# A change to a kernel

A Trainium2 kernel in Tile. Each change is traced through the code before it is run; then its result is given, and at the end why.

## The kernel

This version passes the check below.

~~~python
import math
from functools import partial
from contextlib import ExitStack
import numpy as np
import concourse.bass as bass
import concourse.tile as tile
from concourse import mybir
from concourse.masks import make_identity
from concourse._compat import with_exitstack
F32 = mybir.dt.float32
BF16 = mybir.dt.bfloat16
U8 = mybir.dt.uint8
U32 = mybir.dt.uint32
I32 = mybir.dt.int32
AF = mybir.ActivationFunctionType
ALU = mybir.AluOpType
AX = mybir.AxisListType
PSUM = bass.MemoryType.PSUM
P = 128
EPS = 1e-5
NEG = -1e30
TAKEN = -3e38
MAGIC = 12582912.0
PI_IN = 3.1415925
C1 = 6.28125
C2 = 2.0 * math.pi - C1
NA, NCC = 16, 32
DC = 32
def bc(ap, axis, n):
    ap = ap.unsqueeze(axis)
    shape = list(ap.shape)
    shape[axis] = n
    return ap.broadcast_to(shape)
@with_exitstack
def tile_kernel(ctx: ExitStack, tc: tile.TileContext, a: dict, out: bass.AP):
    nc = tc.nc
    x, cx = a["x"], a["ctx_768"]
    B, T, D = x.shape
    G, DV = cx.shape[1:]
    H, DH = 4, 32
    KTOP = 32
    HID = a["L0_xattn_W1"].shape[1]
    NST = a["L0_xattn_A_re"].shape[1]
    NE, _, NI = a["L0_ffn_rt_gate"].shape
    NT, NG, DK = T // P, G // P, DV // 2
    ND, NH, NIC, NF = D // P, HID // P, NI // P, T // P
    NFFT = 2 * T
    SCALE = 1.0 / float(np.sqrt(np.float32(DH)))
    const = ctx.enter_context(tc.tile_pool(name="const", bufs=1))
    wpool = ctx.enter_context(tc.tile_pool(name="wpool", bufs=5))
    pa = ctx.enter_context(tc.tile_pool(name="pa", bufs=1))
    pk = ctx.enter_context(tc.tile_pool(name="pk", bufs=2))
    pr = ctx.enter_context(tc.tile_pool(name="pr", bufs=1))
    ps_sc = ctx.enter_context(tc.tile_pool(name="ps_sc", bufs=1, space=PSUM))
    ps_ac = ctx.enter_context(tc.tile_pool(name="ps_ac", bufs=1, space=PSUM))
    ps_mm = ctx.enter_context(tc.tile_pool(name="ps_mm", bufs=4, space=PSUM))
    ctx.enter_context(nc.allow_non_contiguous_dma(reason="small vectors"))
    V, S, GP, TE = nc.vector, nc.scalar, nc.gpsimd, nc.tensor
    def bank(name):
        return ps_mm.tile([P, 512], F32, tag="mm", name=name)
    ident = const.tile([P, P], F32, name="ident")
    make_identity(nc, ident)
    ones = const.tile([P, P], F32, name="ones")
    V.memset(ones, 1.0)
    ones16 = const.tile([P, P], BF16, name="ones16")
    V.memset(ones16, 1.0)
    mhalf = const.tile([P, NT], F32, name="mhalf")
    V.memset(mhalf, -0.5)
    alt = const.tile([P, 1], F32, name="alt")
    altrow = const.tile([1, P], F32, name="altrow")
    nc.sync.dma_start(altrow, a["alt"].rearrange("(o p) -> o p", o=1))
    nc.sync.dma_start(alt, a["alt"].rearrange("(p o) -> p o", o=1))
    def load_x(b):
        t = pk.tile([P, NT, D], F32, tag="x", name=f"x{b}")
        nc.sync.dma_start(t, x[b].rearrange("(c p) d -> p c d", p=P))
        return t
    def load_ctx(b):
        t = pa.tile([P, NG, DV], F32, tag="cx", name=f"cx{b}")
        nc.sync.dma_start(t, cx[b].rearrange("(c p) d -> p c d", p=P))
        m = pa.tile([P, G], U8, tag="vm8", name=f"vm8_{b}")
        nc.scalar.dma_start(m, a["mask_BxS2_bf1"][b : b + 1, :].broadcast_to([P, G]))
        return t, m
    x_next, ctx_next = load_x(0), load_ctx(0)
    wq = const.tile([P, ND, P], F32, name="wq")
    nc.sync.dma_start(wq, a["L0_xattn_Wq"].rearrange("(c p) n -> p c n", p=P))
    wk = const.tile([DK, 2, P], F32, name="wk")
    nc.sync.dma_start(wk, a["L0_xattn_Wk"].rearrange("(c p) n -> p c n", p=DK))
    wv = const.tile([DK, 2, D], F32, name="wv")
    nc.sync.dma_start(wv, a["L0_xattn_Wv"].rearrange("(c p) n -> p c n", p=DK))
    tm8 = const.tile([B * NT, P], U8, name="tm8")
    nc.sync.dma_start(tm8, a["mask_BxS_bf1"].rearrange("b (c p) -> (b c) p", p=P))
    tmf = const.tile([B * NT, P], F32, name="tmf")
    V.tensor_copy(tmf, tm8)
    tmask = const.tile([P, B * NT], F32, name="tmask")
    pt = bank("pt_tm")
    TE.transpose(pt[:, : B * NT], tmf, ident[: B * NT, : B * NT])
    V.tensor_copy(tmask, pt[:, : B * NT])
    ftab = const.tile([P, NF, 2, T], F32, name="ftab")
    wfi = const.tile([P, ND, 2 * D], F32, name="wfi")
    wfo = const.tile([P, ND, 2 * D], F32, name="wfo")
    rows = const.tile([P, 2 * D], F32, name="rows")
    gate = const.tile([P, ND, NE], F32, name="gate")
    gin = const.tile([P, D], F32, name="gin")
    bin_ = const.tile([P, D], F32, name="bin_")
    gout = const.tile([P, D], F32, name="gout")
    bout = const.tile([P, D], F32, name="bout")
    gff = const.tile([P, ND], F32, name="gff")
    bff = const.tile([P, ND], F32, name="bff")
    b1 = const.tile([P, NH], F32, name="b1")
    scal = const.tile([P, 3], F32, name="scal")
    iota8 = const.tile([P, NE], F32, name="iota8")
    kr = const.tile([P, NF, D], F32, name="kr")
    ki = const.tile([P, NF, D], F32, name="ki")
    kn = const.tile([1, D], F32, name="kn")
    def row(v, n):
        return v.rearrange("(o d) -> o d", o=1).broadcast_to([n, v.shape[0]])
    def ln_stats(src, name):
        st = pk.tile([P, NT, 6], F32, tag="lnst", name=f"st_{name}")
        mv = pk.tile([P, NT, 2], F32, tag="lnmv", name=f"mv_{name}")
        rs = pk.tile([P, NT], F32, tag="lnrs", name=f"rs_{name}")
        for t in range(NT):
            V.bn_stats(st[:, t, :], src[:, t, :])
            V.bn_aggr(mv[:, t, :], st[:, t, :])
        GP.tensor_scalar(rs, mv[:, :, 1], EPS, None, ALU.add)
        GP.tensor_tensor(rs, rs, mhalf, ALU.pow)
        return mv, rs
    def normalise(dst, src, mv, rs):
        for t in range(NT):
            V.tensor_scalar(dst[:, t, :], src[:, t, :], mv[:, t, 0:1], rs[:, t : t + 1],
                            ALU.subtract, ALU.mult)
    def transposed(src, tag, name, g=None, b=None):
        t_ = pr.tile([P, ND, T], F32, tag=tag, name=name)
        for c in range(ND):
            p_ = bank(f"{name}_p{c}")
            for t in range(NT):
                TE.transpose(p_[:, t * P : (t + 1) * P], src[:, t, c * P : (c + 1) * P], ident)
            if g is None:
                S.copy(t_[:, c, :], p_)
            else:
                S.activation(t_[:, c, :], p_, AF.Identity, bias=b[:, c : c + 1], scale=g[:, c : c + 1])
        return t_
    def setup():
        q = nc.scalar
        us = pr.tile([P, 8, D], F32, tag="yf", name="us")
        raws = pr.tile([P, 4, D], F32, tag="xe", name="raws")
        ats = pr.tile([P, 4, D], F32, tag="hT", name="ats")
        dds = pk.tile([P, 4, D], F32, tag="xr", name="dds")
        ld = us[:, 6, :]
        q.dma_start(ld, row(a["L0_xattn_log_dt"], P))
        for i, n in enumerate(("A_re", "A_im", "C_re", "C_im")):
            r = raws[:, i, :].rearrange("p (c h n) -> p c h n", c=ND, h=2)
            for h in range(2):
                q.dma_start(r[:, :, h, :], a["L0_xattn_" + n].rearrange("(c p) n -> p c n", p=P))
        q.dma_start(scal[:, 0:1], row(a["L0_xattn_mod_gate"], P))
        q.dma_start(scal[:, 1:2], row(a["g_xattn"], P))
        q.dma_start(scal[:, 2:3], row(a["g_ffn"], P))
        q.dma_start(wfi, a["L0_xattn_W_film_in"].rearrange("(c p) n -> p c n", p=P))
        q.dma_start(rows[0:1, :], row(a["L0_xattn_b_film_in"], 1))
        q.dma_start(rows[32:33, :], row(a["L0_xattn_b_film_out"], 1))
        q.dma_start(rows[64:65, :D], row(a["L0_xattn_b2"], 1))
        q.dma_start(gin, row(a["L0_xattn_g_norm_in"], P))
        q.dma_start(bin_, row(a["L0_xattn_b_norm_in"], P))
        nc.sync.dma_start(ftab, a["ftab"].rearrange("(c p) r f -> p c r f", p=P))
        q.dma_start(wfo, a["L0_xattn_W_film_out"].rearrange("(c p) n -> p c n", p=P))
        q.dma_start(gout, row(a["L0_xattn_g_norm_out"], P))
        q.dma_start(bout, row(a["L0_xattn_b_norm_out"], P))
        q.dma_start(gff, a["L0_xattn_g_ffn"].rearrange("(c p) -> p c", p=P))
        q.dma_start(bff, a["L0_xattn_b_ffn"].rearrange("(c p) -> p c", p=P))
        q.dma_start(b1, a["L0_xattn_b1"].rearrange("(c p) -> p c", p=P))
        q.dma_start(gate, a["L0_ffn_gate_w"].rearrange("(c p) e -> p c e", p=P))
        dskip = const.tile([1, D], F32, name="dskip")
        q.dma_start(dskip, row(a["L0_xattn_D_skip"], 1))
        yield
        io = const.tile([P, NCC], I32, name="io")
        GP.iota(io, pattern=[[1, NCC]], base=0, channel_multiplier=0)
        ioc = const.tile([P, NCC], F32, name="ioc")
        GP.tensor_copy(ioc, io)
        ioa = const.tile([P, NA], F32, name="ioa")
        GP.tensor_scalar(ioa, ioc[:, :NA], float(NCC), None, ALU.mult)
        GP.tensor_copy(iota8, ioc[:, :NE])
        S.activation(scal[:, 1:3], scal[:, 1:3], AF.Tanh)
        for w in (wfi, wfo):
            GP.tensor_scalar(w, w, scal[:, 0:1], None, ALU.mult)
        for r0 in (0, 32):
            V.tensor_scalar(rows[r0 : r0 + 1, :D], rows[r0 : r0 + 1, :D],
                            scal[r0 : r0 + 1, 0:1], 1.0, ALU.mult, ALU.add)
            V.tensor_scalar(rows[r0 : r0 + 1, D:], rows[r0 : r0 + 1, D:],
                            scal[r0 : r0 + 1, 0:1], None, ALU.mult)
        for t_ in (gout, bout):
            GP.tensor_scalar(t_, t_, scal[:, 1:2], None, ALU.mult)
        yield
        kx, rx, px, dt = (us[:, i, :] for i in range(4))
        V.tensor_scalar(kx, ld, 1.0 / math.log(2.0), MAGIC, ALU.mult, ALU.add)
        V.tensor_scalar(kx, kx, MAGIC, None, ALU.subtract)
        V.tensor_scalar(kx, kx, -126.0, 127.0, ALU.max, ALU.min)
        V.scalar_tensor_tensor(rx, kx, -0.693359375, ld, ALU.mult, ALU.add)
        V.scalar_tensor_tensor(rx, kx, 2.12194440e-4, rx, ALU.mult, ALU.add)
        V.tensor_scalar(px, rx, 1.0 / 5040, None, ALU.mult)
        for k in (720, 120, 24, 6, 2, 1):
            V.scalar_tensor_tensor(px, px, 1.0 / k, rx, ALU.add, ALU.mult)
        two = us[:, 4, :]
        V.tensor_scalar(two.bitcast(I32), kx, 127.0, 8388608.0, ALU.add, ALU.mult)
        V.scalar_tensor_tensor(dt, px, 1.0, two, ALU.add, ALU.mult)
        yield
        at = {}
        for i, n in enumerate(("A_re", "A_im", "C_re", "C_im")):
            p_ = bank("p_" + n)
            for c in range(ND):
                TE.transpose(p_[:, c * P : (c + 1) * P],
                             raws[:, i, c * P : (c + 1) * P], ident)
            t_ = ats[:, i, :]
            S.copy(t_, p_[:, :D])
            at[n] = t_
        ar, ai, cr, ci = (at[n] for n in ("A_re", "A_im", "C_re", "C_im"))
        dr, di, uu, vv = (dds[:, i, :] for i in range(4))
        V.tensor_mul(dr, ar, dt)
        V.tensor_mul(di, ai, dt)
        def reduced(r, th, k):
            V.tensor_scalar(k, th, 1.0 / (2.0 * math.pi), MAGIC, ALU.mult, ALU.add)
            V.tensor_scalar(k, k, MAGIC, None, ALU.subtract)
            V.scalar_tensor_tensor(r, k, -C1, th, ALU.mult, ALU.add)
            V.scalar_tensor_tensor(r, k, -C2, r, ALU.mult, ALU.add)
            V.tensor_scalar(r, r, PI_IN, -PI_IN, ALU.min, ALU.max)
        def small(tag):
            return us[:, int(tag[1]), :]
        th, e1, w0 = small("u0"), small("u1"), small("u2")
        S.activation(th, dr, AF.Tanh, scale=0.5)
        V.tensor_scalar(w0, th, -1.0, 1.0, ALU.mult, ALU.add)
        V.reciprocal(w0, w0)
        V.scalar_tensor_tensor(e1, th, 2.0, w0, ALU.mult, ALU.mult)
        rd, sb, hs = small("u3"), small("u4"), small("u5")
        reduced(rd, di, w0)
        S.activation(sb, rd, AF.Sin)
        S.activation(hs, rd, AF.Sin, scale=0.5)
        V.scalar_tensor_tensor(hs, hs, -2.0, hs, ALU.mult, ALU.mult)
        er, ei = small("u2"), small("u0")
        V.scalar_tensor_tensor(er, hs, 1.0, e1, ALU.add, ALU.mult)
        V.tensor_add(er, er, hs)
        V.scalar_tensor_tensor(ei, e1, 1.0, sb, ALU.add, ALU.mult)
        xr, xi, w1 = small("u3"), small("u4"), small("u1")
        V.tensor_mul(xr, cr, er)
        V.tensor_mul(w1, ci, ei)
        V.tensor_sub(xr, xr, w1)
        V.tensor_mul(xi, cr, ei)
        V.tensor_mul(w1, ci, er)
        V.tensor_add(xi, xi, w1)
        a2, w2 = small("u5"), small("u2")
        V.tensor_mul(a2, ar, ar)
        V.tensor_mul(w2, ai, ai)
        V.tensor_add(a2, a2, w2)
        V.reciprocal(a2, a2)
        dcr, dci = small("u0"), small("u1")
        V.tensor_mul(dcr, xr, ar)
        V.tensor_mul(w2, xi, ai)
        V.tensor_add(dcr, dcr, w2)
        V.tensor_mul(dcr, dcr, a2)
        V.tensor_mul(dci, xi, ar)
        V.tensor_mul(w2, xr, ai)
        V.tensor_sub(dci, dci, w2)
        V.tensor_mul(dci, dci, a2)
        lo, hi = slice(0, NST), slice(NST, 2 * NST)
        V.tensor_scalar(uu[lo], dcr[lo], 2.0, None, ALU.mult)
        V.tensor_scalar(uu[hi], dci[hi], -2.0, None, ALU.mult)
        V.tensor_scalar(vv[lo], dci[lo], -2.0, None, ALU.mult)
        V.tensor_scalar(vv[hi], dcr[hi], -2.0, None, ALU.mult)
        yield
        ktime = pr.tile([P, NF, D], F32, tag="xm", name="ktime")
        for s in range(D // DC):
            ds = slice(s * DC, (s + 1) * DC)
            def big(pool, tag, n, name):
                return pool.tile([P, DC * n], F32, tag=tag, name=f"{name}{s}").rearrange(
                    "p (d n) -> p d n", n=n)
            ta, tk, tp = big(pk, "ga", NA, "ta"), big(pk, "sg", NA, "tk"), big(pk, "t2", NA, "tp")
            V.tensor_mul(ta, bc(di[:, ds], 2, NA), bc(ioa, 1, DC))
            reduced(ta, ta, tk)
            S.activation(tk, ta, AF.Sin, scale=0.5)
            S.activation(ta, ta, AF.Sin)
            V.scalar_tensor_tensor(tk, tk, -2.0, tk, ALU.mult, ALU.mult)
            V.scalar_tensor_tensor(tk, tk, 1.0, bc(uu[:, ds], 2, NA), ALU.add, ALU.mult)
            GP.tensor_mul(ta, ta, bc(vv[:, ds], 2, NA))
            V.tensor_add(tk, tk, ta)
            GP.tensor_mul(tp, bc(dr[:, ds], 2, NA), bc(ioa, 1, DC))
            S.activation(tp, tp, AF.Exp)
            V.tensor_mul(tp, tp, tk)
            qa, qk, qq = big(pr, "xe", NCC, "qa"), big(pr, "hT", NCC, "qk"), big(pk, "xr", NCC, "qq")
            V.tensor_mul(qa, bc(di[:, ds], 2, NCC), bc(ioc, 1, DC))
            reduced(qa, qa, qk)
            S.activation(qk[lo], qa[lo], AF.Sin, scale=0.5)
            S.activation(qk[hi], qa[hi], AF.Sin)
            V.scalar_tensor_tensor(qk[lo], qk[lo], -2.0, qk[lo], ALU.mult, ALU.mult)
            V.tensor_scalar(qk[lo], qk[lo], 1.0, None, ALU.add)
            GP.tensor_mul(qq, bc(dr[:, ds], 2, NCC), bc(ioc, 1, DC))
            S.activation(qq, qq, AF.Exp)
            V.tensor_mul(qq, qq, qk)
            pz = bank(f"pz{s}")
            for d in range(DC):
                TE.matmul(pz[:NCC, d * NA : (d + 1) * NA], qq[:, d, :], tp[:, d, :],
                          start=True, stop=True)
            z = pz[:NCC].rearrange("p (d t j) -> p j t d", t=NF, j=NA // NF)
            for j in range(NA // NF):
                S.copy(ktime[j * NCC : (j + 1) * NCC, :, ds], z[:, j])
            yield
        V.tensor_add(ktime[0:1, 0, :], ktime[0:1, 0, :], dskip)
        cf = const.tile([P, NF], F32, name="cf")
        V.memset(cf, 2.0 / NFFT)
        V.memset(cf[0:1, 0:1], 1.0 / NFFT)
        for f in range(NF):
            pf = bank(f"pf{f}")
            for r in range(2):
                for t in range(NF):
                    TE.matmul(pf[:, r * D : (r + 1) * D], ftab[:, t, r, f * P : (f + 1) * P],
                              ktime[:, t, :], start=(t == 0), stop=(t == NF - 1))
            V.tensor_scalar(kr[:, f, :], pf[:, :D], cf[:, f : f + 1], None, ALU.mult)
            V.tensor_scalar(ki[:, f, :], pf[:, D:], cf[:, f : f + 1], None, ALU.mult)
        pn = bank("pn_k")
        for t in range(NF):
            TE.matmul(pn[0:1, :D], alt, ktime[:, t, :], start=(t == 0), stop=(t == NF - 1))
        V.tensor_scalar(kn, pn[0:1, :D], 1.0 / NFFT, None, ALU.mult)
        yield
    class St:
        pass
    def attention(b, s):
        nonlocal x_next, ctx_next
        s.x = x_next
        cxt, vm = ctx_next
        cT = pa.tile([DK, 2, G], F32, tag="cT", name=f"cT{b}")
        for k in range(2):
            for q in range(G // 512):
                p_ = bank(f"pc{b}_{k}_{q}")
                for i in range(4):
                    TE.transpose(p_[:DK, i * P : (i + 1) * P],
                                 cxt[:, q * 4 + i, k * DK : (k + 1) * DK], ident)
                S.copy(cT[:, k, q * 512 : (q + 1) * 512], p_[:DK])
        kT = pk.tile([P, G], F32, tag="kT", name=f"kT{b}")
        for q in range(G // 512):
            p_ = bank(f"pk{b}_{q}")
            for k in range(2):
                TE.matmul(p_, wk[:, k, :], cT[:, k, q * 512 : (q + 1) * 512],
                          start=(k == 0), stop=(k == 1))
            S.copy(kT[:, q * 512 : (q + 1) * 512], p_)
        s.xt = pk.tile([P, NT, D], F32, tag="xt", name=f"xt{b}")
        mu = pk.tile([P, NT], F32, tag="mu", name=f"mu{b}")
        va = pk.tile([P, NT], F32, tag="va", name=f"va{b}")
        V.tensor_reduce(mu, s.x, AX.X, ALU.add)
        GP.tensor_scalar(mu, mu, 1.0 / D, None, ALU.mult)
        for t in range(NT):
            V.tensor_scalar(s.xt[:, t, :], s.x[:, t, :], mu[:, t : t + 1], None, ALU.subtract)
            sq = pk.tile([P, D], F32, tag="cn", name=f"sq{b}_{t}")
            S.activation(sq, s.xt[:, t, :], AF.Square, accum_out=va[:, t : t + 1])
        GP.tensor_scalar(va, va, 1.0 / D, EPS, ALU.mult, ALU.add)
        GP.tensor_tensor(va, va, mhalf, ALU.pow)
        for t in range(NT):
            V.tensor_scalar(s.xt[:, t, :], s.xt[:, t, :], va[:, t : t + 1], None, ALU.mult)
        xT = pa.tile([P, ND, T], F32, tag="xT", name=f"xT{b}")
        for c in range(ND):
            p_ = bank(f"px{b}_{c}")
            for t in range(NT):
                TE.transpose(p_[:, t * P : (t + 1) * P], s.xt[:, t, c * P : (c + 1) * P], ident)
            S.copy(xT[:, c, :], p_)
        qT = pk.tile([P, T], F32, tag="qT", name=f"qT{b}")
        p_ = bank(f"pq{b}")
        for c in range(ND):
            TE.matmul(p_, wq[:, c, :], xT[:, c, :], start=(c == 0), stop=(c == ND - 1))
        S.copy(qT, p_)
        mb = pa.tile([P, G], BF16, tag="mb", name=f"mb{b}")
        V.tensor_scalar(mb, vm, -NEG, NEG, ALU.mult, ALU.add)
        nv = pk.tile([P, 2], F32, tag="nv", name=f"nv{b}")
        V.tensor_reduce(nv[:, 0:1], vm, AX.X, ALU.max)
        V.reciprocal(nv[:, 1:2], nv[:, 0:1])
        tw = pk.tile([P, NT], F32, tag="tw", name=f"tw{b}")
        V.tensor_mul(nv[:, 0:1], nv[:, 0:1], nv[:, 1:2])
        V.tensor_scalar(tw, tmask[:, b * NT : (b + 1) * NT], nv[:, 0:1], 1.0 / H,
                        ALU.mult, ALU.mult)
        v = pa.tile([P, NG, D], F32, tag="v", name=f"v{b}")
        for g2 in range(NG // 2):
            p_ = bank(f"pv{b}_{g2}")
            for i in range(2):
                g = 2 * g2 + i
                for k in range(2):
                    TE.matmul(p_[:, i * D : (i + 1) * D], cT[:, k, g * P : (g + 1) * P], wv[:, k, :],
                              start=(k == 0), stop=(k == 1))
            S.copy(v[:, 2 * g2 : 2 * g2 + 2, :].rearrange("p g d -> p (g d)"), p_)
        if b + 1 < B:
            ctx_next = load_ctx(b + 1)
        s.ct = pk.tile([P, ND, T], F32, tag="ct", name=f"ct{b}", bufs=1)
        yield
        for t in range(NT):
            acc = pk.tile([P, G], F32, tag="acc", name=f"acc{b}_{t}")
            for h in range(H):
                hp = slice(h * DH, (h + 1) * DH)
                h1 = slice(h * DH, h * DH + 1)
                n = f"{b}_{t}_{h}"
                pS = ps_sc.tile([P, G], F32, tag="sc", name="pS" + n)
                for q in range(G // 512):
                    qs = slice(q * 512, (q + 1) * 512)
                    TE.matmul(pS[:, qs], qT[hp, t * P : (t + 1) * P], kT[hp, qs],
                              start=True, stop=False)
                    TE.matmul(pS[:, qs], ones16[h1, :], mb[h1, qs], start=False, stop=True)
                sc = pk.tile([P, G], F32, tag="s", name="sc" + n)
                S.copy(sc, pS)
                wk_ = pk.tile([P, G], F32, tag="w", name="wk" + n)
                top = pk.tile([P, KTOP], F32, tag="top", name="top" + n)
                sm = pk.tile([P, 4], F32, tag="sm", name="sm" + n)
                for r in range(KTOP // 8):
                    src = sc if r == 0 else wk_
                    V.max(top[:, r * 8 : r * 8 + 8], src)
                    if r == 0:
                        GP.tensor_scalar(sm[:, 0:1], top[:, 0:1], -SCALE, None, ALU.mult)
                    V.match_replace(wk_, top[:, r * 8 : r * 8 + 8], src, TAKEN)
                S.activation(top, top, AF.Exp, bias=sm[:, 0:1], scale=SCALE, accum_out=sm[:, 1:2])
                S.activation(sc, sc, AF.Exp, bias=sm[:, 0:1], scale=SCALE)
                S.activation(wk_, wk_, AF.Exp, bias=sm[:, 0:1], scale=SCALE)
                GP.tensor_sub(sc, sc, wk_)
                V.reciprocal(sm[:, 2:3], sm[:, 1:2])
                GP.tensor_mul(sm[:, 3:4], sm[:, 2:3], tw[:, t : t + 1])
                if h == 0:
                    V.tensor_scalar(acc, sc, sm[:, 3:4], None, ALU.mult)
                else:
                    V.scalar_tensor_tensor(acc, sc, sm[:, 3:4], acc, ALU.mult, ALU.add)
                yield
            aT = pa.tile([P, NG, P], F32, tag="aT", name=f"aT{b}_{t}")
            for q in range(NG // 4):
                p_ = bank(f"pa{b}_{t}_{q}")
                for i in range(4):
                    g = 4 * q + i
                    TE.transpose(p_[:, i * P : (i + 1) * P], acc[:, g * P : (g + 1) * P], ident)
                S.copy(aT[:, 4 * q : 4 * q + 4, :].rearrange("p g t -> p (g t)"), p_)
            p_ = bank(f"pct{b}_{t}")
            for g in range(NG):
                TE.matmul(p_[:, :D], aT[:, g, :], v[:, g, :], start=(g == 0), stop=(g == NG - 1))
            cn = pk.tile([P, D], F32, tag="cn", name=f"cn{b}_{t}")
            S.copy(cn, p_[:, :D])
            p2 = bank(f"pcT{b}_{t}")
            for c in range(ND):
                TE.transpose(p2[:, c * P : (c + 1) * P], cn[:, c * P : (c + 1) * P], ident)
            S.copy(s.ct[:, :, t * P : (t + 1) * P],
                   p2[:, : ND * P].rearrange("p (c t) -> p c t", c=ND))
    def film(w, r0, s, t, name):
        p_ = bank(name)
        for c in range(ND):
            TE.matmul(p_, s.ct[:, c, t * P : (t + 1) * P], w[:, c, :], start=(c == 0), stop=False)
        TE.matmul(p_, ones[r0 : r0 + 1, :], rows[r0 : r0 + 1, :], start=False, stop=True)
        return p_
    def wtile(name, ap):
        t_ = wpool.tile([P, 1024], F32, tag="w", name=name)
        k = ap.shape[0] // P
        t3 = t_.rearrange("p (c n) -> p c n", c=k)
        nc.sync.dma_start(t3, ap.rearrange("(c p) n -> p c n", p=P))
        return t3
    def expert(e, b):
        names = ("gate", "up", "down")
        if e < 0:
            return [wtile(f"sh_{n}{b}", a["L0_ffn_sh_" + n]) for n in names]
        return [wtile(f"rt_{n}{b}_{e}", a["L0_ffn_rt_" + n][e]) for n in names]
    def add_to(acc, i, n, lhs, rhs):
        for t in range(NT):
            TE.matmul(acc[:, t, :], lhs(t), rhs, start=(i == 0 and t % 2 == 0),
                      stop=(i == n - 1), skip_group_check=True)
    def cols(ga, t):
        return ga[:, t * P : (t + 1) * P]
    def rest(b, s):
        w1 = [wtile(f"w1_{b}_{c}", a["L0_xattn_W1"][c * P : (c + 1) * P, :]) for c in range(ND)]
        w2 = [wtile(f"w2_{b}_{c}", a["L0_xattn_W2"][c * 512 : (c + 1) * 512, :]) for c in range(NH // 4)]
        mv, rs = ln_stats(s.xt, f"b{b}")
        xm = pr.tile([P, NT, D], F32, tag="xm", name=f"xm{b}")
        normalise(xm, s.xt, mv, rs)
        for t in range(NT):
            p_ = film(wfi, 0, s, t, f"pfi{b}_{t}")
            GP.tensor_mul(xm[:, t, :], xm[:, t, :], gin)
            GP.tensor_add(xm[:, t, :], xm[:, t, :], bin_)
            V.tensor_mul(xm[:, t, :], xm[:, t, :], p_[:, :D])
            V.tensor_add(xm[:, t, :], xm[:, t, :], p_[:, D:])
            yield
        yf = pr.tile([P, NF, 2, D], F32, tag="yf", name=f"yf{b}")
        for f in range(NF):
            p_ = bank(f"pxf{b}_{f}")
            for r in range(2):
                for t in range(NF):
                    TE.matmul(p_[:, r * D : (r + 1) * D], ftab[:, t, r, f * P : (f + 1) * P],
                              xm[:, t, :], start=(t == 0), stop=(t == NF - 1))
            p3 = p_.rearrange("p (r d) -> p r d", r=2)
            t2 = pk.tile([P, 2, D], F32, tag="t2", name=f"t2_{b}_{f}")
            V.tensor_mul(yf[:, f], p3, bc(kr[:, f, :], 1, 2))
            V.tensor_mul(t2, p3, bc(ki[:, f, :], 1, 2))
            GP.tensor_sub(yf[:, f, 0, :], yf[:, f, 0, :], t2[:, 1, :])
            GP.tensor_add(yf[:, f, 1, :], yf[:, f, 1, :], t2[:, 0, :])
            yield
        p_ = bank(f"pxn{b}")
        for t in range(NF):
            TE.matmul(p_[0:1, :D], alt, xm[:, t, :], start=(t == 0), stop=(t == NF - 1))
        yn = pk.tile([1, D], F32, tag="yn", name=f"yn{b}")
        V.tensor_mul(yn, p_[0:1, :D], kn)
        xr = pk.tile([P, NT, D], F32, tag="xr", name=f"xr{b}")
        for t in range(NT):
            p_ = bank(f"py{b}_{t}")
            for f in range(NF):
                for r in range(2):
                    TE.matmul(p_[:, :D], ftab[:, f, r, t * P : (t + 1) * P], yf[:, f, r, :],
                              start=(f == 0 and r == 0), stop=False)
            TE.matmul(p_[:, :D], altrow, yn, start=False, stop=True)
            S.copy(xr[:, t, :], p_[:, :D])
            p_ = film(wfo, 32, s, t, f"pfo{b}_{t}")
            V.tensor_mul(xr[:, t, :], xr[:, t, :], p_[:, :D])
            V.tensor_add(xr[:, t, :], xr[:, t, :], p_[:, D:])
            GP.tensor_add(xr[:, t, :], xr[:, t, :], s.xt[:, t, :])
            yield
        mv, rs = ln_stats(xr, f"c{b}")
        hh = pr.tile([P, NT, D], F32, tag="xm", name=f"hh{b}")
        normalise(hh, xr, mv, rs)
        hT = transposed(hh, "hT", f"hT{b}", gff, bff)
        acc = ps_ac.tile([P, NT, D], F32, tag="ac", name=f"am{b}")
        for k in range(NH):
            p_ = bank(f"pm{b}_{k}")
            for c in range(ND):
                TE.matmul(p_, w1[c][:, 0, k * P : (k + 1) * P], hT[:, c, :],
                          start=(c == 0), stop=(c == ND - 1))
            ga = pk.tile([P, T], F32, tag="ga", name=f"ga{b}_{k}")
            S.activation(ga, p_, AF.Gelu, bias=b1[:, k : k + 1])
            add_to(acc, k, NH + 1, lambda t: ga[:, t * P : (t + 1) * P], w2[k // 4][:, k % 4, :])
            if k % 2:
                yield
        add_to(acc, NH, NH + 1, lambda t: ones[64:65, :], rows[64:65, :D])
        ew = expert(-1, b)
        V.tensor_add(xr, xr, acc)
        mv, rs = ln_stats(xr, f"d{b}")
        normalise(xr, xr, mv, rs)
        for t in range(NT):
            GP.tensor_mul(xr[:, t, :], xr[:, t, :], gout)
            GP.tensor_add(s.x[:, t, :], s.x[:, t, :], bout)
            GP.tensor_add(xr[:, t, :], xr[:, t, :], s.x[:, t, :])
        yield
        mv, rs = ln_stats(xr, f"e{b}")
        hd = pr.tile([P, NT, D], F32, tag="xm", name=f"hd{b}")
        normalise(hd, xr, mv, rs)
        hdT = transposed(hd, "hT", f"hdT{b}")
        pg = bank(f"pg{b}")
        for t in range(NT):
            for c in range(ND):
                TE.matmul(pg[:, t * NE : (t + 1) * NE], hdT[:, c, t * P : (t + 1) * P], gate[:, c, :],
                          start=(c == 0), stop=(c == ND - 1))
        lg = pk.tile([P, NT, NE], F32, tag="lg", name=f"lg{b}", bufs=1)
        V.tensor_copy(lg, pg[:, : NT * NE].rearrange("p (t e) -> p t e", e=NE))
        mx = pk.tile([P, NT, 8], F32, tag="mx", name=f"mx{b}", bufs=1)
        ix = pk.tile([P, NT, 8], U32, tag="ix", name=f"ix{b}", bufs=1)
        for t in range(NT):
            V.max(mx[:, t, :], lg[:, t, :])
            V.max_index(ix[:, t, :], mx[:, t, :], lg[:, t, :])
        fx = pk.tile([P, NT], F32, tag="fx", name=f"fx{b}", bufs=1)
        V.tensor_copy(fx, ix[:, :, 0])
        sg_ = pk.tile([P, NT], F32, tag="sg_", name=f"sgm{b}", bufs=1)
        S.activation(sg_, mx[:, :, 0], AF.Exp, scale=-1.0)
        V.tensor_scalar(sg_, sg_, 1.0, None, ALU.add)
        V.reciprocal(sg_, sg_)
        we = pk.tile([P, NT, NE], F32, tag="we", name=f"we{b}", bufs=1)
        pw = bank(f"pw{b}")
        for t in range(NT):
            V.tensor_scalar(we[:, t, :], iota8, fx[:, t : t + 1], sg_[:, t : t + 1],
                            ALU.is_equal, ALU.mult)
            TE.transpose(pw[:NE, t * P : (t + 1) * P], we[:, t, :], ident)
        wT = pk.tile([NE, T], F32, tag="wT", name=f"wT{b}", bufs=1)
        V.tensor_copy(wT, pw[:NE])
        yield
        acc = ps_ac.tile([P, NT, D], F32, tag="ac", name=f"ae{b}")
        n = (NE + 1) * NIC
        late = None
        for e in range(-1, NE):
            wg, wu, wd = ew
            if e + 1 < NE:
                ew = expert(e + 1, b)
            if e < 0:
                xe = hdT
            else:
                pb = bank(f"pb{b}_{e}")
                TE.matmul(pb, ident[:NE, e : e + 1].broadcast_to([NE, P]), wT, start=True, stop=True)
                xe = pr.tile([P, ND, T], F32, tag="xe", name=f"xe{b}_{e}")
                V.tensor_mul(xe, hdT, bc(pb, 1, ND))
            for i in range(NIC):
                isl = slice(i * P, (i + 1) * P)
                p1, p2 = bank(f"p1_{b}_{e}_{i}"), bank(f"p2_{b}_{e}_{i}")
                for p_, w in ((p1, wg), (p2, wu)):
                    for c in range(ND):
                        TE.matmul(p_, w[:, c, isl], xe[:, c, :], start=(c == 0), stop=(c == ND - 1))
                sg = pk.tile([P, T], F32, tag="sg", name=f"sg{b}_{e}_{i}")
                S.activation(sg, p1, AF.Silu)
                ga = pk.tile([P, T], F32, tag="ga", name=f"ge{b}_{e}_{i}")
                V.tensor_mul(ga, sg, p2)
                if late is not None:
                    late()
                late = partial(add_to, acc, (e + 1) * NIC + i, n, partial(cols, ga), wd[:, i, :])
                if i % 2:
                    yield
        late()
        V.scalar_tensor_tensor(xr, acc, scal[:, 2:3], xr, ALU.mult, ALU.add)
        nc.sync.dma_start(out[b].rearrange("(c p) d -> p c d", p=P), xr)
        yield
    def together(first, second):
        (g1, n1), (g2, n2) = first, second
        i1 = i2 = 0
        live1, live2 = g1 is not None, g2 is not None
        while live1 or live2:
            if live1 and (not live2 or i1 * n2 <= i2 * n1):
                live1 = next(g1, StopIteration) is not StopIteration
                i1 += 1
            elif live2:
                live2 = next(g2, StopIteration) is not StopIteration
                i2 += 1
    n_att, n_rest, n_set = NT * H + 2, 38, 6 + D // DC
    before = None
    for b in range(B):
        s = St()
        other = (setup(), n_set) if before is None else (rest(b - 1, before), n_rest)
        together((attention(b, s), n_att), other)
        if b + 1 < B:
            x_next = load_x(b + 1)
        before = s
    together((None, 1), (rest(B - 1, before), n_rest))
_INS = [
    "x", "ctx_768", "mask_BxS_bf1", "mask_BxS2_bf1", "g_xattn", "g_ffn",
    *("L0_xattn_" + n for n in (
        "Wq Wk Wv W_film_in b_film_in W_film_out b_film_out g_norm_in b_norm_in g_norm_out b_norm_out "
        "g_ffn b_ffn W1 b1 W2 b2 log_dt A_re A_im C_re C_im D_skip mod_gate").split()),
    *("L0_ffn_" + n for n in "gate_w sh_gate sh_up sh_down rt_gate rt_up rt_down".split()),
]
def _tables(t):
    k = np.outer(np.arange(t), np.arange(t)) % (2 * t)
    w = k * (np.pi / t)
    alt = np.where(np.arange(P) % 2, -1.0, 1.0)
    return {"ftab": np.stack([np.cos(w), -np.sin(w)], 1).astype(np.float32), "alt": alt.astype(np.float32)}
def kernel(**inputs):
    import concourse.bacc as _bacc
    from concourse.bass_utils import run_bass_kernel_spmd as _run
    nc = _bacc.Bacc("TRN2", target_bir_lowering=False, num_devices=1)
    given = {n: np.ascontiguousarray(inputs[n]) for n in _INS}
    for n, v in given.items():
        if v.dtype == np.bool_:
            given[n] = v.view(np.uint8)
    given["L0_xattn_mod_gate"] = given["L0_xattn_mod_gate"].reshape(1)
    shape = given["x"].shape
    given.update(_tables(shape[1]))
    arrays, args = {}, {}
    for n, v in given.items():
        arrays[f"in_{n}_dram"] = v
        args[n] = nc.dram_tensor(f"in_{n}_dram", v.shape, mybir.dt.from_np(v.dtype), kind="ExternalInput").ap()
    o = nc.dram_tensor("out_0_dram", shape, F32, kind="ExternalOutput").ap()
    with tile.TileContext(nc) as tc:
        tile_kernel(tc, args, o)
    r = _run(nc, [arrays], core_ids=[0])
    return r.results[0]["out_0_dram"]
~~~

## The check

Each version is built for the chip and then run in the instruction-level simulator with its race detector on. The run must end, and the outputs must be finite and agree with the reference within bounds. A version can fail by a data race, a semaphore race, a deadlock, NaN or inf, wrong values, a read of memory that it has not written, or a refusal by the build. The simulator fills memory that was never written with NaN and refuses most reads of bytes that still belong to an earlier tile. Tile gives a tile its slot at its first write; tiles of one tag take their slots in the order in which the code first writes them, while other ready work may be reordered; a deadlock over slots is found when the kernel is built.

## Change 1, to the kernel above

~~~diff
--- before.py
+++ after.py
@@ -46,11 +46,16 @@
     ND, NH, NIC, NF = D // P, HID // P, NI // P, T // P
     NFFT = 2 * T
     SCALE = 1.0 / float(np.sqrt(np.float32(DH)))
+    GROUPS = [range(0, 4), range(4, 7), range(7, 8)]
+    CAPS = [len(g) * T for g in GROUPS]
+    NBLK = [c // P + NE - 1 for c in CAPS]
+    ROWS = [NE * c + (NE - 1) * P for c in CAPS]
     const = ctx.enter_context(tc.tile_pool(name="const", bufs=1))
     wpool = ctx.enter_context(tc.tile_pool(name="wpool", bufs=5))
     pa = ctx.enter_context(tc.tile_pool(name="pa", bufs=1))
     pk = ctx.enter_context(tc.tile_pool(name="pk", bufs=2))
     pr = ctx.enter_context(tc.tile_pool(name="pr", bufs=1))
+    dr = ctx.enter_context(tc.tile_pool(name="dr", bufs=1, space=bass.MemoryType.DRAM))
     ps_sc = ctx.enter_context(tc.tile_pool(name="ps_sc", bufs=1, space=PSUM))
     ps_ac = ctx.enter_context(tc.tile_pool(name="ps_ac", bufs=1, space=PSUM))
     ps_mm = ctx.enter_context(tc.tile_pool(name="ps_mm", bufs=4, space=PSUM))
@@ -64,6 +69,10 @@
     V.memset(ones, 1.0)
     ones16 = const.tile([P, P], BF16, name="ones16")
     V.memset(ones16, 1.0)
+    before16 = const.tile([P, P], BF16, name="before16")
+    V.memset(before16, 1.0)
+    GP.affine_select(before16, before16, pattern=[[1, P]], compare_op=ALU.is_gt, fill=0.0,
+                     base=0, channel_multiplier=-1)
     mhalf = const.tile([P, NT], F32, name="mhalf")
     V.memset(mhalf, -0.5)
     alt = const.tile([P, 1], F32, name="alt")
@@ -109,6 +118,14 @@
     b1 = const.tile([P, NH], F32, name="b1")
     scal = const.tile([P, 3], F32, name="scal")
     iota8 = const.tile([P, NE], F32, name="iota8")
+    iotab = const.tile([P, NCC], F32, name="iotab")
+    xtab = [dr.tile([r, D], F32, name=f"xtab{i}") for i, r in enumerate(ROWS)]
+    ytab = [dr.tile([r, D], F32, name=f"ytab{i}") for i, r in enumerate(ROWS)]
+    cum = [const.tile([P, NT + 1, NE], BF16, name=f"cum{i}") for i in range(len(GROUPS))]
+    idx = [const.tile([P, c // P], I32, name=f"idx{i}") for i, c in enumerate(CAPS)]
+    blk = [const.tile([P, 2, n], I32, name=f"blk{i}") for i, n in enumerate(NBLK)]
+    for t_ in cum:
+        GP.memset(t_, 0.0)
     kr = const.tile([P, NF, D], F32, name="kr")
     ki = const.tile([P, NF, D], F32, name="ki")
     kn = const.tile([1, D], F32, name="kn")
@@ -170,6 +187,13 @@
         q.dma_start(gate, a["L0_ffn_gate_w"].rearrange("(c p) e -> p c e", p=P))
         dskip = const.tile([1, D], F32, name="dskip")
         q.dma_start(dskip, row(a["L0_xattn_D_skip"], 1))
+        zero = wpool.tile([P, 1024], F32, tag="w", name="zero")
+        GP.memset(zero, 0.0)
+        for t_, r in zip(xtab, ROWS):
+            for r0 in range(0, r, 512):
+                n = min(512, r - r0) // P
+                nc.sync.dma_start(t_[r0 : r0 + n * P, :].rearrange("(p n) d -> p (n d)", n=n),
+                                  zero[:, : n * D])
         yield
         io = const.tile([P, NCC], I32, name="io")
         GP.iota(io, pattern=[[1, NCC]], base=0, channel_multiplier=0)
@@ -178,6 +202,7 @@
         ioa = const.tile([P, NA], F32, name="ioa")
         GP.tensor_scalar(ioa, ioc[:, :NA], float(NCC), None, ALU.mult)
         GP.tensor_copy(iota8, ioc[:, :NE])
+        GP.tensor_copy(iotab, ioc)
         S.activation(scal[:, 1:3], scal[:, 1:3], AF.Tanh)
         for w in (wfi, wfo):
             GP.tensor_scalar(w, w, scal[:, 0:1], None, ALU.mult)
@@ -357,7 +382,7 @@
             for t in range(NT):
                 TE.transpose(p_[:, t * P : (t + 1) * P], s.xt[:, t, c * P : (c + 1) * P], ident)
             S.copy(xT[:, c, :], p_)
-        qT = pk.tile([P, T], F32, tag="qT", name=f"qT{b}")
+        qT = pk.tile([P, T], F32, tag="qT", name=f"qT{b}", bufs=1)
         p_ = bank(f"pq{b}")
         for c in range(ND):
             TE.matmul(p_, wq[:, c, :], xT[:, c, :], start=(c == 0), stop=(c == ND - 1))
@@ -447,11 +472,8 @@
         t3 = t_.rearrange("p (c n) -> p c n", c=k)
         nc.sync.dma_start(t3, ap.rearrange("(c p) n -> p c n", p=P))
         return t3
-    def expert(e, b):
-        names = ("gate", "up", "down")
-        if e < 0:
-            return [wtile(f"sh_{n}{b}", a["L0_ffn_sh_" + n]) for n in names]
-        return [wtile(f"rt_{n}{b}_{e}", a["L0_ffn_rt_" + n][e]) for n in names]
+    def shared(b):
+        return [wtile(f"sh_{n}{b}", a["L0_ffn_sh_" + n]) for n in ("gate", "up", "down")]
     def add_to(acc, i, n, lhs, rhs):
         for t in range(NT):
             TE.matmul(acc[:, t, :], lhs(t), rhs, start=(i == 0 and t % 2 == 0),
@@ -488,7 +510,7 @@
         p_ = bank(f"pxn{b}")
         for t in range(NF):
             TE.matmul(p_[0:1, :D], alt, xm[:, t, :], start=(t == 0), stop=(t == NF - 1))
-        yn = pk.tile([1, D], F32, tag="yn", name=f"yn{b}")
+        yn = pk.tile([1, D], F32, tag="yn", name=f"yn{b}", bufs=1)
         V.tensor_mul(yn, p_[0:1, :D], kn)
         xr = pk.tile([P, NT, D], F32, tag="xr", name=f"xr{b}")
         for t in range(NT):
@@ -520,7 +542,7 @@
             if k % 2:
                 yield
         add_to(acc, NH, NH + 1, lambda t: ones[64:65, :], rows[64:65, :D])
-        ew = expert(-1, b)
+        ew = shared(b)
         V.tensor_add(xr, xr, acc)
         mv, rs = ln_stats(xr, f"d{b}")
         normalise(xr, xr, mv, rs)
@@ -551,47 +573,126 @@
         S.activation(sg_, mx[:, :, 0], AF.Exp, scale=-1.0)
         V.tensor_scalar(sg_, sg_, 1.0, None, ALU.add)
         V.reciprocal(sg_, sg_)
-        we = pk.tile([P, NT, NE], F32, tag="we", name=f"we{b}", bufs=1)
+        gi, b0 = group_of(b)
+        oh = pk.tile([P, NT, NE], BF16, tag="oh", name=f"oh{b}", bufs=1)
+        cu = cum[gi]
+        for t in range(NT):
+            V.tensor_scalar(oh[:, t, :], iota8, fx[:, t : t + 1], None, ALU.is_equal)
+            V.tensor_add(cu[:, t + 1, :], cu[:, t, :], oh[:, t, :])
         pw = bank(f"pw{b}")
-        for t in range(NT):
-            V.tensor_scalar(we[:, t, :], iota8, fx[:, t : t + 1], sg_[:, t : t + 1],
-                            ALU.is_equal, ALU.mult)
-            TE.transpose(pw[:NE, t * P : (t + 1) * P], we[:, t, :], ident)
-        wT = pk.tile([NE, T], F32, tag="wT", name=f"wT{b}", bufs=1)
-        V.tensor_copy(wT, pw[:NE])
+        oh2 = oh.rearrange("p t e -> p (t e)")
+        TE.matmul(pw[:, : NT * NE], before16, oh2, start=True, stop=False)
+        TE.matmul(pw[:, : NT * NE], ones16, cu[:, :NT, :].rearrange("p t e -> p (t e)"),
+                  start=False, stop=True)
+        rk = pk.tile([P, NT, NE], F32, tag="rk", name=f"rk{b}", bufs=1)
+        V.tensor_mul(rk, pw[:, : NT * NE].rearrange("p (t e) -> p t e", e=NE), oh)
+        rn = pk.tile([P, NT], F32, tag="rn", name=f"rn{b}", bufs=1)
+        V.tensor_reduce(rn, rk, AX.X, ALU.add)
+        V.scalar_tensor_tensor(rn, fx, float(CAPS[gi]), rn, ALU.mult, ALU.add)
+        ix_ = idx[gi][:, (b - b0) * NT : (b - b0 + 1) * NT]
+        V.tensor_copy(ix_, rn)
+        V.tensor_copy(cu[:, 0, :], cu[:, NT, :])
+        for t in range(NT):
+            GP.tensor_scalar(hd[:, t, :], hd[:, t, :], sg_[:, t : t + 1], None, ALU.mult)
+        for t in range(NT):
+            GP.indirect_dma_start(out=xtab[gi], out_offset=bass.IndirectOffsetOnAxis(ap=ix_[:, t : t + 1], axis=0),
+                                  in_=hd[:, t, :], in_offset=None)
+        if b + 1 == b0 + len(GROUPS[gi]):
+            blocks_of(gi)
         yield
         acc = ps_ac.tile([P, NT, D], F32, tag="ac", name=f"ae{b}")
-        n = (NE + 1) * NIC
+        wg, wu, wd = ew
         late = None
-        for e in range(-1, NE):
-            wg, wu, wd = ew
-            if e + 1 < NE:
-                ew = expert(e + 1, b)
-            if e < 0:
-                xe = hdT
-            else:
-                pb = bank(f"pb{b}_{e}")
-                TE.matmul(pb, ident[:NE, e : e + 1].broadcast_to([NE, P]), wT, start=True, stop=True)
-                xe = pr.tile([P, ND, T], F32, tag="xe", name=f"xe{b}_{e}")
-                V.tensor_mul(xe, hdT, bc(pb, 1, ND))
-            for i in range(NIC):
-                isl = slice(i * P, (i + 1) * P)
-                p1, p2 = bank(f"p1_{b}_{e}_{i}"), bank(f"p2_{b}_{e}_{i}")
-                for p_, w in ((p1, wg), (p2, wu)):
-                    for c in range(ND):
-                        TE.matmul(p_, w[:, c, isl], xe[:, c, :], start=(c == 0), stop=(c == ND - 1))
-                sg = pk.tile([P, T], F32, tag="sg", name=f"sg{b}_{e}_{i}")
-                S.activation(sg, p1, AF.Silu)
-                ga = pk.tile([P, T], F32, tag="ga", name=f"ge{b}_{e}_{i}")
-                V.tensor_mul(ga, sg, p2)
-                if late is not None:
-                    late()
-                late = partial(add_to, acc, (e + 1) * NIC + i, n, partial(cols, ga), wd[:, i, :])
-                if i % 2:
-                    yield
+        for i in range(NIC):
+            isl = slice(i * P, (i + 1) * P)
+            p1, p2 = bank(f"p1_{b}_{i}"), bank(f"p2_{b}_{i}")
+            for p_, w in ((p1, wg), (p2, wu)):
+                for c in range(ND):
+                    TE.matmul(p_, w[:, c, isl], hdT[:, c, :], start=(c == 0), stop=(c == ND - 1))
+            sg = pk.tile([P, T], F32, tag="sg", name=f"sg{b}_{i}")
+            S.activation(sg, p1, AF.Silu)
+            ga = pk.tile([P, T], F32, tag="ga", name=f"ge{b}_{i}")
+            V.tensor_mul(ga, sg, p2)
+            if late is not None:
+                late()
+            late = partial(add_to, acc, i, NIC, partial(cols, ga), wd[:, i, :])
+            if i % 2:
+                yield
         late()
         V.scalar_tensor_tensor(xr, acc, scal[:, 2:3], xr, ALU.mult, ALU.add)
         nc.sync.dma_start(out[b].rearrange("(c p) d -> p c d", p=P), xr)
+        yield
+    def group_of(b):
+        gi = next(i for i, g in enumerate(GROUPS) if b in g)
+        return gi, GROUPS[gi][0]
+    def blocks_of(gi):
+        n = NBLK[gi]
+        pc = bank(f"pcnt{gi}")
+        TE.matmul(pc[:, :NE], ones16, cum[gi][:, 0, :], start=True, stop=True)
+        w_ = pk.tile([P, 4, NE], F32, tag="bw", name=f"bw{gi}", bufs=1)
+        nb, en = w_[:, 0, :], w_[:, 1, :]
+        V.tensor_scalar(nb, pc[:, :NE], 63.5, 1.0 / P, ALU.add, ALU.mult)
+        V.tensor_scalar(nb, nb, MAGIC, MAGIC, ALU.add, ALU.subtract)
+        V.tensor_copy(en[:, 0:1], nb[:, 0:1])
+        for e in range(1, NE):
+            V.tensor_add(en[:, e : e + 1], en[:, e - 1 : e], nb[:, e : e + 1])
+        cm = pk.tile([P, 2, n, NE - 1], F32, tag="cm", name=f"cm{gi}", bufs=1)
+        V.tensor_tensor(cm[:, 0], bc(iotab[:, :n], 2, NE - 1), bc(en[:, : NE - 1], 1, n), ALU.is_ge)
+        V.tensor_mul(cm[:, 1], cm[:, 0], bc(nb[:, : NE - 1], 1, n))
+        rd = pk.tile([P, 2, n], F32, tag="rd", name=f"rd{gi}", bufs=1)
+        V.tensor_reduce(rd, cm, AX.X, ALU.add)
+        V.tensor_sub(rd[:, 1], iotab[:, :n], rd[:, 1])
+        V.tensor_scalar(rd[:, 1], rd[:, 1], float(P), None, ALU.mult)
+        V.scalar_tensor_tensor(rd[:, 1], rd[:, 0], float(CAPS[gi]), rd[:, 1], ALU.mult, ALU.add)
+        V.tensor_copy(blk[gi], rd)
+    def block(gi, i):
+        n = f"{gi}_{i}"
+        e = nc.sync.value_load(blk[gi][0:1, 0, i : i + 1], min_val=0, max_val=NE - 1)
+        r = nc.sync.value_load(blk[gi][0:1, 1, i : i + 1], min_val=0, max_val=ROWS[gi] - P)
+        xb = pk.tile([P, D], F32, tag="xb", name=f"xb{n}")
+        nc.sync.dma_start(xb, xtab[gi][bass.ds(r, P), :])
+        wg, wu, wd = (wtile(f"rt_{m}{n}", a["L0_ffn_rt_" + m][bass.ds(e, 1)].rearrange("o k n -> (o k) n"))
+                      for m in ("gate", "up", "down"))
+        p_ = bank(f"pxb{n}")
+        for c in range(ND):
+            TE.transpose(p_[:, c * P : (c + 1) * P], xb[:, c * P : (c + 1) * P], ident)
+        xT = pk.tile([P, ND, P], F32, tag="xbT", name=f"xbT{n}")
+        S.copy(xT.rearrange("p c t -> p (c t)"), p_[:, : ND * P])
+        p1, p2 = bank(f"pg{n}"), bank(f"pu{n}")
+        for p_, w in ((p1, wg), (p2, wu)):
+            for k in range(NIC):
+                for c in range(ND):
+                    TE.matmul(p_[:, k * P : (k + 1) * P], w[:, c, k * P : (k + 1) * P], xT[:, c, :],
+                              start=(c == 0), stop=(c == ND - 1))
+        sg = pk.tile([P, T], F32, tag="sg", name=f"sgr{n}")
+        S.activation(sg, p1, AF.Silu)
+        ga = pk.tile([P, T], F32, tag="ga", name=f"ger{n}")
+        V.tensor_mul(ga, sg, p2)
+        def down():
+            py = bank(f"pyr{n}")
+            for k in range(NIC):
+                TE.matmul(py[:, :D], ga[:, k * P : (k + 1) * P], wd[:, k, :],
+                          start=(k == 0), stop=(k == NIC - 1))
+            yb = pk.tile([P, D], F32, tag="yb", name=f"yb{n}")
+            S.activation(yb, py[:, :D], AF.Copy, scale=scal[:, 2:3])
+            nc.sync.dma_start(ytab[gi][bass.ds(r, P), :], yb)
+        return down
+    def routed(gi):
+        late = None
+        for i in range(NBLK[gi]):
+            now = block(gi, i)
+            if late is not None:
+                late()
+            late = now
+            yield
+        late()
+        for b in GROUPS[gi]:
+            yg = pr.tile([P, NT, D], F32, tag="xe", name=f"yg{b}")
+            for t in range(NT):
+                j = (b - GROUPS[gi][0]) * NT + t
+                GP.indirect_dma_start(out=yg[:, t, :], out_offset=None, in_=ytab[gi],
+                                      in_offset=bass.IndirectOffsetOnAxis(ap=idx[gi][:, j : j + 1], axis=0))
+            GP.dma_start(out[b].rearrange("(c p) d -> p c d", p=P), yg, accum_op=ALU.add)
         yield
     def together(first, second):
         (g1, n1), (g2, n2) = first, second
@@ -604,16 +705,35 @@
             elif live2:
                 live2 = next(g2, StopIteration) is not StopIteration
                 i2 += 1
-    n_att, n_rest, n_set = NT * H + 2, 38, 6 + D // DC
+    def parts(gens):
+        for g in gens:
+            yield from g
+    def some(g, n):
+        for _ in range(n):
+            if next(g, StopIteration) is StopIteration:
+                return
+            yield
+    n_att, n_rest, n_set = NT * H + 2, 22, 6 + D // DC
+    n_r = [n + 1 for n in NBLK]
+    r0, r1, r2 = (routed(i) for i in range(3))
+    extra = {5: (r0, 8), 6: (r0, 8), 7: (r0, n_r[0] - 16)}
     before = None
     for b in range(B):
         s = St()
-        other = (setup(), n_set) if before is None else (rest(b - 1, before), n_rest)
+        if before is None:
+            other = (setup(), n_set)
+        else:
+            gens, n = [rest(b - 1, before)], n_rest
+            if b in extra:
+                gens.insert(0, some(*extra[b]))
+                n += extra[b][1]
+            other = (parts(gens), n)
         together((attention(b, s), n_att), other)
         if b + 1 < B:
             x_next = load_x(b + 1)
         before = s
-    together((None, 1), (rest(B - 1, before), n_rest))
+    together((rest(B - 1, before), n_rest), (r1, n_r[1]))
+    together((None, 1), (r2, n_r[2]))
 _INS = [
     "x", "ctx_768", "mask_BxS_bf1", "mask_BxS2_bf1", "g_xattn", "g_ffn",
     *("L0_xattn_" + n for n in (
~~~

### Trace

1. Hunks in order.
- Constants `GROUPS`, `CAPS`, `NBLK`, `ROWS`; DRAM pool `dr`.
- `before16`, a BF16 triangle from `affine_select`.
- `iotab`, `xtab`, `ytab`, `cum`, `idx`, `blk`; memset of `cum`.
- `setup`: tile `zero` in wpool tag "w", zero-fill of `xtab`; copy into `iotab`.
- `qT` and `yn` get `bufs=1`; `expert` becomes `shared`.
- `rest`: `oh`, `cu`, bank `pw`, `rk`, `rn`, `idx`, scaling of `hd`, indirect scatter; shared expert only.
- New `blocks_of`, `block`, `routed`: tags "w", "mm", "sg", "ga", "xe", "xb", "xbT", "yb"; dynamic DMAs; accumulating DMA into `out`.
- Driver: `r0` in three pieces, `r1` beside the last `rest`, `r2` alone.

2. Shapes. `S.copy(t_[:, c, :], p_)` gives T = 512, NT = 4. `film` fills a 512-wide bank with 2D, so D = 256. `wtile` holds 1024 per partition, so NI = 512, NIC = 4. `GROUPS` implies B = 8; NE is taken as 8 from `iota8`, and the shapes themselves are not printed. CAPS = 2048, 1536, 512; NBLK = 23, 19, 11; ROWS = 17280, 13184, 4992; n_r = 24, 20, 12. NBLK fits `iotab` with 32 columns.

3. Name `dr`. `setup` assigns its own local `dr`; the pool is used only outside `setup`. Zero-fill of ROWS 17280: 33 pieces of 512 rows, then 384 rows with n = 3; the table is fully covered.

4. Low precision? `V.tensor_add(cu[:, t + 1, :], ...)` is an elementwise BF16 add with counts up to 16 per partition, exact. Both matmuls on `pw` have BF16 on both sides and FP32 output. The rank is earlier partitions in the same tile plus all of `cu[:, t]`; `cu[:, 0] = cu[:, NT]` carries it to the next batch. The row fx·CAP + rank is unique and below NE·CAP, which meets the Trainium skill's rule (DMA: Bandwidth & Descriptors) that scatter indices be unique.

5. `blocks_of`. (c + 63.5)/128 rounded: c = 0 gives 0, c = 1 gives 1, c = 128 gives 1, c = 129 gives 2, so it is the ceiling. Spare blocks fall on expert 7: the largest row is 7·CAP + 22·128 = 17152 = ROWS − P. Blocks are disjoint and each gathered row lies in a written block.

6. Does `r0` run to its end? `routed(0)` yields 23 times in the loop and once after the combine: 24 steps. `some` takes 8 + 8 + 8 = 24. It starts at b = 5, after `rest(3)` called `blocks_of(0)` in the b = 4 pass. The accumulate into `out[0..3]` follows the plain stores in code order.

7. wpool tag "w" has `bufs=5`. Inside `routed`, `late` keeps `wd` of block i−1 live while block i loads three tiles: four slots. Across a pause the picture changes. At b = 5, `some(r0, 8)` ends after block 7 with `down` of block 7 pending, so `wd7` holds one slot until b = 6. `rest(4)` then loads `w1` (2 tiles) and `w2` (NH//4 tiles; `w1` is 1024 wide, NH = 8, 2 tiles): 1 + 4 = 5, which fits. `shared` follows after their last readers: 1 + 3. For `r0` the "w" tag closes, provided slots come from the free pool as Tile's allocator does.

8. Tag "ga" in `pk`, 2 slots. `ger0_7` is read only in the pending `down`, so one slot is held through `rest(4)`. The MLP loop writes `ga`, and `add_to` reads it at once: one free slot suffices. The shared-expert loop defers its reader:
- i = 0: `V.tensor_mul(ga, sg, p2)` writes `ge4_0` into the free slot; `late` is only stored.
- i = 1: `ge4_1` is written before `late()` reads `ge4_0`. Live in code order: `ger0_7`, `ge4_0`, `ge4_1`, three tiles on two slots.

9. Is that a deadlock? Other ready work may be reordered. `late()` for `ge4_0` needs only `ge4_0`, `wd` and `acc`; it does not depend on `ge4_1`, so it can be scheduled first and frees the slot. Step 8's count is a stall, not a cycle, on this tag alone.

10. Can the pending `down` itself move? Its `py = bank(...)` has tag "mm", and tiles of one tag are first written in code order. `pyr0_7` is first written in the b = 6 pass, after every "mm" bank of `rest(4)`, and after `pxb`, `pg`, `pu` of block 8. So `wd7` and `ger0_7` are truly held until then. At resumption, block 8 writes `ger0_8` into the other slot once `ge4_3` is read, and the banks rotate with four slots. `pyr0_7` needs only earlier "mm" tiles first written, which happens. This closes.

11. The final pass, `together((rest(7), 22), (r1, 20))`, interleaves the two on tag "w". The rule `i1 * 20 <= i2 * 22`: step one goes to `rest(7)`, which loads `w1` ×2 and `w2` ×2, four slots. With i1 = 1, 20 <= 0 is false, so `r1` runs block 0. `wtile` asks for `wg` (fifth slot), `wu`, `wd` (none free).

12. When do `w1`/`w2` free? Their readers are the MLP matmuls into `bank(f"pm{b}_{k}")` and `add_to`, after 4 + 4 + 4 yields of `rest`. Those banks are "mm" tiles that come in code order after `pg1_0` and `pu1_0` of block 0. `pu1_0` is first written by the matmul reading `wu`. The chain:
- `wu` waits for a "w" slot.
- `wg` holds the fifth slot, and its readers write `pg1_0` needing only `xT`; after them the slot frees and `wu` takes it.
- `pu1_0` is written, `wu` frees, `wd` of block 0 takes the single slot.
So block 0 passes through one slot, and the suspicion moves to block 1.

13. Block 1 comes two steps later: with i1 = 2, i2 = 1, 40 <= 22 is false. `routed` calls `block(gi, 1)` before `late()`. Slots: `w1` ×2, `w2` ×2, `wd` of block 0. `wg` of block 1 needs a slot.
- `wd0` frees only after `down` of block 0, whose bank `pyr1_0` is first written after `pg1_1` in code order.
- `pg1_1` is first written by the matmul that reads `wg` of block 1.
- `w1`/`w2` free only after the `pm7_k` banks, later still in "mm" order.
Every holder waits on `pg1_1`, which waits on a slot: a cycle, fixed by the tag order on every schedule.

14. Remaining places. Tag "xe" for `yg` is otherwise used only in `setup` now. `qT` with `bufs=1` is read within its own `attention`. The accumulating DMA is issued from GpSimd, as the Trainium skill (DMA: Bandwidth & Descriptors) requires. SBUF grows by `xb`, `xbT`, `yb` (6 KiB) and small tiles, against 2 KiB from `qT` and 1 KiB from `yn`; G is not printed, so the total cannot be formed. Whether the builder accepts `value_load`, `bass.ds` sources and the number of registers they need is not shown by the printed lines.

15. Weighing. A build refusal for space or registers is possible but unshown. The "w" slot cycle of step 13, between `rest(7)` and `r1`, follows from printed lines and the tag ordering, and slot deadlocks are found at build, ahead of any run-time fault. The forecast is a deadlock reported when the kernel is built.

Verdict before the run: it deadlocks (chance of passing: 6 in 100).

### Result

The version deadlocked.

~~~text
DeadlockException: Deadlock detected!
Tile rt_gate1_1_11193 (needed by I-11194, InstDMACopy from kernel.py::473) is waiting for a slot of tag 'w' of pool 'wpool' (bufs=5); all of that tag's slots are held by rt_down1_0_11136, w1_7_0_11078, w1_7_1_11080, w2_7_0_11082, w2_7_1_11084.
If the tiles on a line above must be live at the same time, raise bufs= for their tag or give some of them another tag.
  line 765, in kernel: with tile.TileContext(nc) as tc:
~~~

## Trying a fix

Step 13 found this cycle. The message's waiting `rt_gate1_1` is block 1's `wg`; the five `w` holders are `rt_down1_0`, `w1_7_0`, `w1_7_1`, `w2_7_0` and `w2_7_1`. A repair must put `down` before the next `block`, needing no additional slot.

~~~diff
--- before.py
+++ after.py
@@ -681,8 +681,7 @@
         late = None
         for i in range(NBLK[gi]):
-            now = block(gi, i)
             if late is not None:
                 late()
-            late = now
+            late = block(gi, i)
             yield
         late()
~~~

Each `pyr` bank now precedes the next block's banks in tag `mm`, so `down` can free the old `wd` before the next `wg` needs it. Beside four MLP weights, gate, up and down pass through the fifth slot in turn; beside three shared weights, two slots remain. Tag `ga` needs no new slot either, and SBUF use is unchanged. The remaining risk is a fault that the deadlock hid, in the dynamic reads, the scatter and gather, or the accumulating DMA. Chance of passing: 72 in 100.

The patched version passed the check.

The pass confirms that the reordering cures the cycle; it was not run on a chip. "A repair must put `down` before the next `block`" is too strong: running `down` inside `block`, before the `w` tiles are requested, also puts `pyr` ahead of `pg`. The patch gives up running `down` after the next block's matmuls, also in `r0` and in `r2`, where no rival needed that. No other printed place shows the slip.

## Why change 1 failed

The check's own rule decides: tiles of one tag are first written in code order. A holder therefore cannot release its slot when its reader first writes a bank that comes later in tag "mm" than the bank which the waiting tile feeds. Before the change only `rest` used tag "w" of `wpool`, and there no reader of one expert's weights had to wait for a bank fed by the next expert's: the deferred `add_to` writes into `acc`, which has its own tag. The build stops while the instructions are being ordered, so no program exists and nothing reaches a chip.

The trace in hindsight. Step 13 decided it. The message bears out its waiting tile and its five holders; it does not show the order in tag "mm", which rests on the code and on the patch that changes that order and passes. Step 12's passage of block 0 through one slot holds too. Step 2 took NE = 8 without printed shapes, and no result confirms that number. Step 14's balance of SBUF left out a saving: the change also removes `wT`, 2 KiB per partition, and the smaller `we`. It left space and registers open: the patched version has the same tiles and passed, which settles space and shows that the builder accepts `value_load` and the `bass.ds` sources. It runs `down` sooner, so a row value is live for less of the code, and the failing version's own need of registers stays untested.

To carry over. When a change interleaves two generators on one pool tag, count the tiles live at each yield and at each new request, deferred readers included, against `bufs`. If the count is exceeded, check whether every holder still has a reader that must wait for the tile asking for the slot, for instance because it first writes a tile of another shared tag that comes later in code order than the one the waiting tile feeds. If so, no holder can release; moving a deferred reader so that its own tile comes ahead of that one can break the cycle.
